# A change to a kernel

A Trainium2 kernel in Tile for eight cores. Each change is traced through the code before it is run; then its result is given, and at the end why.

## The inputs

From the reference program:

~~~python
kernel_name = 'mk_adaln_d1_jaxref_r8_443441'
~~~

The reference program's inputs, by name, type and shape, before any split over the cores:

~~~text
L0_attn_hidden_states: bfloat16 [8, 512, 128]
L0_attn_Wq: bfloat16 [128, 1024]
L0_attn_Wk: bfloat16 [128, 1024]
L0_attn_Wv: bfloat16 [128, 1024]
L0_attn_Wo: bfloat16 [1024, 128]
L0_attn_rel_bias: bfloat16 [32, 16]
L0_ffn_Wg: bfloat16 [8, 128]
L0_ffn_W1: bfloat16 [8, 352, 128]
L0_ffn_W2: bfloat16 [8, 352, 128]
L0_ffn_W3: bfloat16 [8, 128, 352]
L0_c: bfloat16 [8, 128]
L0_wmod: bfloat16 [128, 768]
~~~

## The kernel

This version passes the check below.

~~~python
import ml_dtypes
import numpy as np
from concourse import mybir
import concourse.bass as bass
F = mybir.dt.float32
FR = mybir.dt.float32r
BF = mybir.dt.bfloat16
U32 = mybir.dt.uint32
A = mybir.AluOpType
AF = mybir.ActivationFunctionType
AX = mybir.AxisListType
S, D, H, DK, E, HID = 512, 128, 16, 64, 8, 352
NB, MAXD = 32, 128
SHIFT = 20.0
NEARW = 474
H0 = (0, 128, 224)
GL = 601
RL = 1023
def input_shard_spec():
    ax = ("core_a", "core_b", "hbm")
    return {"L0_attn_hidden_states": (ax, None, None), "L0_c": (ax, None)}
def _bucket(rp):
    rp = np.asarray(rp)
    nb = NB // 2
    ret = (rp > 0).astype(np.int32) * nb
    a = np.abs(rp)
    me = nb // 2
    f = np.maximum(a, 1).astype(np.float32)
    large = me + (np.log(f / np.float32(me)) / np.float32(np.log(MAXD / me)) * np.float32(nb - me)).astype(np.int32)
    large = np.minimum(large, nb - 1)
    return ret + np.where(a < me, a, large)
def _consts():
    n = np.arange(GL)
    oh = np.zeros((NB, GL), np.float32)
    oh[_bucket(383 - n), n] += 1.0
    oh[15] -= 1.0
    dl = np.zeros((NB, 128), np.float32)
    dl[31] += 1.0
    dl[15] -= 1.0
    rel = np.concatenate([oh, dl], 1)
    sel = np.zeros((E, E, 128), np.float32)
    for e in range(E):
        sel[e, e] = 1.0
    return rel, sel.reshape(E, E * 128), np.eye(128, dtype=np.float32)
EBW = {
    0: {0: (0, 218), 1: (0, 256), 2: (0, 256), 3: None},
    1: {0: None, 1: (0, 90), 2: (0, 218), 3: (0, 256)},
}
def kernel(tc, ins, outs):
    nc = tc.nc
    rel_np, sel_np, eye_np = _consts()
    rel_d = nc.inline_tensor(rel_np.astype(ml_dtypes.bfloat16), name="c_rel")
    eye_d = nc.inline_tensor(eye_np, name="c_eye")
    rel2 = np.zeros((NB, RL), np.float32)
    rel2[_bucket(S - 1 - np.arange(RL)), np.arange(RL)] = 1.0
    rel2_d = nc.inline_tensor(rel2, name="c_rel2")
    bex = nc.dram_tensor("bias_rows", [8, 2, 128, RL - 127], F)
    rscr = nc.dram_tensor("r_scratch", [H, RL], F)
    gscr = nc.dram_tensor("g_scratch", [H, GL], F)
    x_in, c_in = ins["L0_attn_hidden_states"], ins["L0_c"]
    PE, ACT, DVE, POOL = (
        mybir.EngineType.PE,
        mybir.EngineType.Activation,
        mybir.EngineType.DVE,
        mybir.EngineType.Pool,
    )
    with tc.sbuf_pool(name="sb", bufs=1) as sb, tc.sbuf_pool(name="wk", bufs=1) as wk, tc.sbuf_pool(
        name="nz", bufs=2
    ) as nz, tc.sbuf_pool(name="fw", bufs=3) as fw, tc.psum_pool(
        name="ps", bufs=1
    ) as ps, tc.sbuf_pool(name="ebp", bufs=3) as ebp, tc.sbuf_pool(name="pp", bufs=5) as pp:
        SP = mybir.EngineType.SP
        EVERY = {PE, ACT, DVE, POOL, SP}
        pro = tc.manual_schedule(engines=EVERY)
        pro.__enter__()
        c_b = sb.tile([128, 1], BF, name="c_b")
        nc.scalar.dma_start(c_b[:], c_in[0:1, :].rearrange("o d -> d o"))
        x_b = sb.tile([128, 4, 128], BF, name="x_b")
        nc.sync.dma_start(x_b[:].rearrange("p (h c) d -> p h c d", h=2), x_in[0].rearrange("(h p c) d -> p h c d", h=2, c=2))
        wmod_b = sb.tile([128, 768], BF, name="wmod_b")
        nc.scalar.dma_start(wmod_b[:], ins["L0_wmod"][:, :])
        nc.scalar.preload_act_table_set("silu_and_others")
        eye = sb.tile([128, 128], F, name="eye")
        nc.sync.dma_start(eye[:], eye_d[:, :])
        relc = sb.tile([NB, GL + 128], BF, name="relc")
        nc.gpsimd.dma_start(relc[:], rel_d[:, :])
        rb_b = sb.tile([NB, H], BF, name="rb_b")
        nc.gpsimd.dma_start(rb_b[:], ins["L0_attn_rel_bias"][:, :])
        wq = sb.tile([128, 1024], BF, name="wq")
        nc.sync.dma_start(wq[:], ins["L0_attn_Wq"][:, :])
        wkk = sb.tile([128, 1024], BF, name="wkk")
        nc.sync.dma_start(wkk[:], ins["L0_attn_Wk"][:, :])
        wv = sb.tile([128, 1024], FR, name="wv")
        nc.gpsimd.dma_start(wv[:], ins["L0_attn_Wv"][:, :])
        warm = sb.tile([128, S], BF, name="warm")
        nc.vector.memset(warm[:], 0.0)
        shiftc = sb.tile([128, 1], F, name="shiftc")
        nc.vector.memset(shiftc[:], -SHIFT)
        epsc = sb.tile([128, 1], F, name="epsc")
        nc.vector.memset(epsc[:], 1e-5)
        nhalf = sb.tile([128, 2], F, name="nhalf")
        nc.vector.memset(nhalf[:], -0.5)
        addc = sb.tile([128, 4], F, name="addc")
        nc.vector.memset(addc[:, 0:4:2], 0.0)
        nc.vector.memset(addc[:, 1:4:2], 1.0)
        vt = sb.tile([128, 4, 8, 3, 64], FR, name="vt")
        nc.gpsimd.memset(vt[:, :, :, 1, :].bitcast(F), 1.0)
        iot = sb.tile([128, 2, E], F, name="iot")
        for e in range(E):
            nc.gpsimd.memset(iot[:, :, e], float(e))
        modv = sb.tile([128, 4], F, name="modv")
        gB = sb.tile([128, 128], F, name="gB")
        gB0 = sb.tile([128, 128], F, name="gB0")
        clow = sb.tile([128, H], F, name="clow")
        ot = sb.tile([128, 8, S], FR, name="ot")
        x2 = sb.tile([128, 4, 128], F, name="x2")
        def gtile(shape, name, dt=F):
            return ps.tile(shape, dt, name=name, tag="g", bufs=3)
        def htile(h, shape, name):
            return ps.tile(shape, F, name=name, tag="m") if h else gtile(shape, name)
        wps = ps.tile([128, S], F, name="wps", tag="m")
        def warmup(n):
            for _ in range(n):
                nc.tensor.matmul(wps[:], warm[:, 0:128], warm[:], start=True, stop=True)
        def filler(n, t=None):
            t = t or ps.tile([128, S], F, name="fil", tag="m")
            for _ in range(n):
                nc.tensor.matmul(t[:], warm[:, 0:128], warm[:], start=True, stop=True)
        sc = wk.tile([128, 1], F, name="sc")
        nc.scalar.activation(sc[:], c_b[:], AF.Silu)
        nc.scalar.preload_act_table_set("natural_log_exp_and_others")
        scp = wk.tile([128, 2], BF, name="scp")
        nc.vector.tensor_copy(scp[:, 0:1], sc[:])
        st = wk.tile([128, 4, 6], F, name="st")
        mv = wk.tile([128, 4, 2], F, name="mv")
        for c in range(4):
            nc.vector.bn_stats(st[:, c, :], x_b[:, c, :])
        nc.vector.tensor_tensor(scp[:, 1:2], sc[:], scp[:, 0:1], op=A.subtract)
        for c in range(4):
            nc.vector.bn_aggr(mv[:, c, :], st[:, c, :])
        rs = wk.tile([128, 4], F, name="rs")
        nc.scalar.activation(rs[:], mv[:, :, 1], AF.Ln, bias=epsc[:, 0:1])
        rstd = wk.tile([128, 4], F, name="rstd")
        nc.scalar.activation(rstd[:], rs[:], AF.Exp, scale=-0.5)
        rb = wk.tile([NB, H], F, name="rb")
        nc.vector.tensor_copy(rb[:], rb_b[:])
        warmup(9)
        gsb = wk.tile([H, GL], F, name="gsb")
        halves = ((0, 301), (301, GL))
        gps = [gtile([H, 301], "gps") for _ in halves]
        mp = gtile([128, 512], "mp")
        for n, i in enumerate((0, 1, 3, 4)):
            for k in range(2):
                nc.tensor.matmul(
                    mp[:, n : n + 1], wmod_b[:, i * 128 : (i + 1) * 128], scp[:, k : k + 1], start=(k == 0), stop=(k == 1)
                )
        for g, (lo, hi) in zip(gps, halves):
            nc.tensor.matmul(g[:, 0 : hi - lo], rb_b[:], relc[:, lo:hi], start=True, stop=True)
            nc.scalar.activation(gsb[:, lo:hi], g[:, 0 : hi - lo], AF.Exp)
        nc.sync.dma_start(gscr[:, :], gsb[:])
        xh = wk.tile([128, 4, 128], F, name="xh", tag="xh")
        h32 = wk.tile([128, S], F, name="h32", tag="h32")
        hh = sb.tile([128, S], BF, name="hh")
        hl = sb.tile([128, S], BF, name="hl")
        hhr = sb.tile([128, S], BF, name="hhr")
        hlr = sb.tile([128, S], BF, name="hlr")
        hr = sb.tile([128, S], FR, name="hr")
        hTs = []
        for c in range(4):
            nc.vector.tensor_scalar(xh[:, c, :], x_b[:, c, :], mv[:, c, 0:1], rstd[:, c : c + 1], op0=A.subtract, op1=A.mult)
            if c == 1:
                nc.vector.tensor_tensor(modv[:], mp[:, 0:4], addc[:], op=A.add)
            if c % 2 == 0:
                hTs.append(gtile([128, 256], "hT"))
            nc.tensor.transpose(hTs[-1][:, c % 2 * 128 : c % 2 * 128 + 128], xh[:, c, :], eye[:])
        for h in range(2):
            cols = slice(h * 256, h * 256 + 256)
            nc.scalar.activation(
                h32[:, cols].rearrange("d (p c) -> d c p", c=2),
                hTs[h][:].rearrange("d (c p) -> d c p", c=2),
                AF.Identity,
                bias=modv[:, 0:1],
                scale=modv[:, 1:2],
            )
            nc.vector.tensor_copy(hh[:, cols], h32[:, cols])
            nc.vector.tensor_tensor(hl[:, cols], h32[:, cols], hh[:, cols], op=A.subtract)
        warmup(4)
        nc.scalar.copy(hhr[:], hh[:, ::-1])
        nc.vector.tensor_copy(hlr[:], hl[:, ::-1])
        nc.gpsimd.tensor_copy(hr[:], h32[:, ::-1])
        vtc = sb.tile([128, 2, 8, 2, 64], FR, name="vtc")
        def low_table():
            mp2 = htile(1, [128, H], "mp2")
            nc.tensor.matmul(mp2[:], relc[:, GL : GL + 128], rb_b[:], start=True, stop=True)
            nc.scalar.activation(clow[:], mp2[:], AF.Exp)
            for a in range(2):
                nc.gpsimd.tensor_copy(
                    vtc[:, a, :, 1 - a, :],
                    clow[:].rearrange("p (i a) -> p a i", a=2)[:, a, :].unsqueeze(2).to_broadcast([128, 8, 64]),
                )
        gaT = sb.tile([128, 1], F, name="gaT")
        scB = wk.tile([128, 2, 128], BF, name="scB", tag="scB")
        def gate_rows():
            for k in range(2):
                nc.gpsimd.tensor_copy(scB[:, k, :], scp[:, k : k + 1].to_broadcast([128, 128]))
        def gate_vectors():
            mp3 = gtile([128, 129], "mp3")
            for k in range(2):
                nc.tensor.matmul(
                    mp3[:, 0:128], scB[:, k, :], wmod_b[:, 5 * 128 : 6 * 128], start=(k == 0), stop=(k == 1), skip_group_check=True
                )
            for k in range(2):
                nc.tensor.matmul(
                    mp3[:, 128:129], wmod_b[:, 2 * 128 : 3 * 128], scp[:, k : k + 1], start=False, stop=(k == 1), skip_group_check=True
                )
            sg2 = wk.tile([128, 129], F, name="sg2")
            nc.vector.tensor_scalar(sg2[:], mp3[:], 0.0, 2.0, op0=A.is_ge, op1=A.mult)
            gn_ = wk.tile([128, 129], F, name="gn_")
            nc.vector.tensor_scalar(gn_[:], mp3[:], -1.0, 0.25, op0=A.mult, op1=A.max)
            nc.vector.tensor_tensor(gn_[:], gn_[:], mp3[:], op=A.max)
            nc.vector.scalar_tensor_tensor(gB[:], sg2[:, 0:128], -1.0, gn_[:, 0:128], op0=A.add, op1=A.mult)
            nc.vector.scalar_tensor_tensor(gaT[:], sg2[:, 128:129], -1.0, gn_[:, 128:129], op0=A.add, op1=A.mult)
        def load_eb(i):
            t = ebp.tile([128, 2, NEARW], F, name="eb")
            g0 = gscr[2 * i : 2 * i + 2, :]
            nc.sync.dma_start(t[:], bass.AP(tensor=g0.tensor, offset=g0.offset, ap=[[1, 128], [GL, 2], [1, NEARW]]))
            return t
        wo_b = sb.tile([128, 8, 128], BF, name="wo_b")
        wg_b = sb.tile([E, 128], BF, name="wg_b")
        w3t = sb.tile([128, 3, E, 128], BF, name="w3t")
        w1t = sb.tile([128, E * HID], BF, name="w1t")
        w2t = sb.tile([128, E * HID], BF, name="w2t")
        wo_r = sb.tile([128, 8, 128], FR, name="wo_r")
        wgf = wk.tile([E, 128], F, name="wgf")
        sel8 = wk.tile([8, 4, 2, 64], FR, name="sel8", tag="h32")
        zr = wk.tile([8, 2, 64], F, name="zr")
        def late_loads(n):
            if n == 2:
                nc.sync.dma_start(wo_b[:], ins["L0_attn_Wo"].rearrange("(c p) d -> p c d", p=128))
                nc.sync.dma_start(wg_b[:], ins["L0_ffn_Wg"][:, :])
            if n == 4:
                for u, h0 in enumerate(H0):
                    nc.sync.dma_start_transpose(
                        w3t[:, u, :, :].rearrange("p e d -> p (e d)"),
                        ins["L0_ffn_W3"].rearrange("e d h -> (e d) h")[:, h0 : h0 + 128],
                    )
            if n == 6:
                nc.sync.dma_start_transpose(w1t[:, 0 : E * HID], ins["L0_ffn_W1"].rearrange("e h d -> (e h) d"))
            if n == 8:
                nc.sync.dma_start_transpose(w2t[:, 0 : E * HID], ins["L0_ffn_W2"].rearrange("e h d -> (e h) d"))
        def late_prep(n):
            if n == 2:
                gate_rows()
            if n == 3:
                nc.gpsimd.tensor_copy(wgf[:], wg_b[:])
                nc.gpsimd.memset(onec[:], 1.0)
            if n == 6:
                nc.gpsimd.tensor_copy(gB0[:], gB[:])
                nc.gpsimd.memset(gB0[0 : H0[1] + 128 - H0[2], :], 0.0)
            if n == 12:
                for a in range(2):
                    nc.gpsimd.tensor_copy(
                        sel8[:, :, a, :], eye[0:8, a * 4 : a * 4 + 4].unsqueeze(2).to_broadcast([8, 4, 64])
                    )
            if n == 8:
                nc.gpsimd.tensor_copy(wo_r[:, 0:4, :], wo_b[:, 0:4, :])
            if n == 9:
                nc.gpsimd.tensor_copy(wo_r[:, 4:8, :], wo_b[:, 4:8, :])
        qk_hi = sb.tile([128, 8, 2, S], BF, name="qk_hi")
        qk_lo = sb.tile([128, 8, 2, S], BF, name="qk_lo")
        NQ = S // 2
        def proj_qk(i):
            for m, (w, hs_) in enumerate(((wq, (hh, hl)), (wkk, (hhr, hlr)))):
                pj = gtile([128, S], "prj") if i else psa.tile([128, S], F, name="prj0", tag="sp", bufs=2)
                for n in range(2):
                    nc.tensor.matmul(pj[:], w[:, i * 128 : (i + 1) * 128], hs_[n][:], start=(n == 0), stop=(n == 1))
                nc.scalar.copy(qk_hi[:, i, m, :], pj[:])
                nc.vector.tensor_tensor(qk_lo[:, i, m, :], pj[:], qk_hi[:, i, m, :], op=A.subtract)
        def proj_v(j, half):
            pj = htile(j == 3 and half == 0, [128, S], "prv")
            rev = slice((3 - j) * 128, (4 - j) * 128)
            nc.tensor.matmul(pj[:], hr[:, rev], wv[:, half * 512 : (half + 1) * 512], start=True, stop=True)
            srcv = pj[:].rearrange("p (h u d) -> p h u d", u=2, d=64)
            dst = vt[:, j, half * 4 : half * 4 + 4, 0:3:2, :]
            if j % 2:
                nc.vector.tensor_copy(dst, srcv)
            else:
                nc.scalar.copy(dst, srcv)
            if j == 3:
                hs_ = slice(half * 4, half * 4 + 4)
                for a in range(2):
                    nc.gpsimd.tensor_tensor(
                        vtc[:, a, hs_, a, :],
                        vt[:, 3, hs_, 2 * a, :].bitcast(F),
                        clow[:].rearrange("p (i a) -> p a i", a=2)[:, a, hs_].unsqueeze(2).to_broadcast([128, 4, 64]),
                        op=A.mult,
                    )
        Ps, pvt, ozt = {}, {}, {}
        later = []
        JU = {0: ((0, 1), (2, 3)), 1: ((1, 2), (3, 0))}
        def scores(s, u):
            h, i = s
            q0 = h * NQ
            sp = psa.tile([128, 2, 2, NQ], F, name="sp", tag="sp", bufs=2)
            P = pp.tile([128, 2, 2, NQ], FR, name="P")
            for g, j in enumerate(JU[h][u]):
                for n, (kk, qq) in enumerate(((qk_hi, qk_hi), (qk_lo, qk_hi), (qk_hi, qk_lo))):
                    for a in range(2):
                        r = slice(a * 64, a * 64 + 64)
                        nc.tensor.matmul(
                            sp[:, a, g, :],
                            kk[r, i, 1, (3 - j) * 128 : (4 - j) * 128],
                            qq[r, i, 0, q0 : q0 + NQ],
                            start=(n == 0 and g == 0),
                            stop=(n == 2),
                            skip_group_check=True,
                        )
            nc.scalar.activation(P[:], sp[:], AF.Exp, bias=shiftc[:, 0:1], scale=0.25)
            for g, j in enumerate(JU[h][u]):
                if EBW[h][j]:
                    w = EBW[h][j][1]
                    m0 = q0 - 128 * j + 256
                    args = (P[:, :, g, 0:w], P[:, :, g, 0:w].bitcast(F), ebs[s][:, :, m0 : m0 + w])
                    if (h, j) in ((0, 1), (1, 3)) or (s, j) == ((1, 7), 2):
                        later.append((u, args))
                    else:
                        nc.gpsimd.tensor_tensor(*args, op=A.mult)
            Ps[s, u] = P
        def late_mults(us=(0, 1)):
            for u, args in later:
                if u in us:
                    nc.vector.tensor_tensor(*args, op=A.mult)
            later[:] = [x for x in later if x[0] not in us]
        def pv(s):
            h, i = s
            t = gtile([128, 2, NQ], "pv") if s == SL[15] else ps.tile([128, 2, NQ], F, name="pv", tag="m")
            for u in range(2):
                P = Ps.pop((s, u))
                for g, j in enumerate(JU[h][u]):
                    for a in range(2):
                        nc.tensor.matmul(
                            t[:, a, :],
                            (vtc[:, a, i, :, :] if (h, j) == (0, 3) else vt[:, j, i, a : a + 2, :]).rearrange("p u d -> p (u d)"),
                            P[:, a, g, :],
                            start=(u == 0 and g == 0 and a == 0),
                            stop=(u == 1 and g == 1),
                            skip_group_check=True,
                        )
            pvt[s] = t
        def slot_no(s):
            return s[0] * 8 + s[1]
        def evac(s):
            t = pvt.pop(s)
            k = slot_no(s)
            if k % 2 == 0:
                ozt[k // 2] = nz.tile([128, 2, 2, NQ], F, name="oz", bufs=2)
            oz = ozt[k // 2]
            if k == 15:
                nc.scalar.copy(oz[:, k % 2], t[:])
            else:
                nc.vector.tensor_copy(oz[:, k % 2], t[:])
            for dst in ("zr", "zc") if k >= 14 else ("zc",):
                for a in range(2):
                    z = 64 - a * 64
                    row = oz[z : z + 1, k % 2, a, :].rearrange("o (x y) -> o x y", x=4)
                    if dst == "zr":
                        nc.sync.dma_start(zr[a * 4 : a * 4 + 4, k - 14, :], row)
                    else:
                        nc.sync.dma_start(zc[k * 8 + a * 4 : k * 8 + a * 4 + 4, :], row)
        zris = []
        def recip(k):
            if not zris:
                zris.append(wk.tile([8, 2, 64], FR, name="zri", tag="scB"))
            zri = zris[0]
            with nc.allow_low_precision(reason="fp32r matmul operand"):
                nc.vector.reciprocal(zri[:, k - 14, :], zr[:, k - 14, :])
        def spread(k):
            rz = ps.tile([128, 4, NQ // 4], F, name="rz", tag="m")
            for x in range(4):
                nc.tensor.matmul(
                    rz[:, x, :],
                    sel8[:, x, :, :].rearrange("p a d -> p (a d)"),
                    zris[0][:, k - 14, :],
                    start=(x == 0),
                    stop=True,
                    skip_group_check=True,
                )
            inv = rz[:].rearrange("p x y -> p (x y)")
            if k == 15:
                norm_scale(k, inv)
            else:
                rs14 = nz.tile([128, 2, NQ], F, name="lnz", bufs=2)
                nc.scalar.copy(rs14[:, 0, :], inv)
                norm_scale(k, rs14[:, 0, :], nc.gpsimd)
        def norm_scale(k, rz, eng=None):
            h, i = SL[k]
            oz = ozt[k // 2]
            for a in range(2):
                r = slice(a * 64, a * 64 + 64)
                (eng or nc.vector).tensor_tensor(
                    ot[r, i, h * NQ : (h + 1) * NQ].rearrange("k (c p) -> k p c", c=2),
                    oz[r, k % 2, a, :].rearrange("k (p c) -> k p c", c=2),
                    rz[r, :].rearrange("k (p c) -> k p c", c=2),
                    op=A.mult,
                )
        lnzs = {}
        def norm_ln(k):
            oz = ozt[k // 2]
            lnz = nz.tile([128, 2, NQ], F, name="lnz", bufs=2)
            for a in range(2):
                o, z = a * 64, 64 - a * 64
                nc.scalar.activation(lnz[o : o + 64, :, :], oz[z : z + 64, :, a, :], AF.Ln)
            lnzs[k] = lnz
        def norm_exp(k):
            nc.scalar.activation(lnzs[k][:], lnzs[k][:], AF.Exp, scale=-1.0)
        def norm_pair_scale(k):
            for j in range(2):
                norm_scale(k + j, lnzs[k][:, j, :])
        zc = sb.tile([128, NQ // 4], F, name="zc")
        okz = sb.tile([128, 1], F, name="okz")
        okb = sb.tile([H, 1], F, name="okb")
        onec = sb.tile([128, 1], F, name="onec")
        flag = sb.tile([1, 1], mybir.dt.int32, name="flag")
        def in_range(ok, src, lo, hi, shape, name, tag):
            g1 = wk.tile(shape, F, name=name, tag=tag)
            nc.vector.tensor_scalar(g1[:], src[:], lo, None, op0=A.is_ge)
            nc.vector.scalar_tensor_tensor(g1[:], src[:], hi, g1[:], op0=A.is_le, op1=A.mult)
            nc.vector.tensor_reduce(ok[:], g1[:], axis=AX.X, op=A.min)
        def bias_check():
            in_range(okb, gsb, float(np.exp(-30.0)), float(np.exp(30.0)), [H, GL], "gbs", "xh")
        def z_check():
            in_range(okz, zc, 2.0**-60, 2.0**60, [128, NQ // 4], "gzs", "gzs")
        def z_count():
            t = htile(1, [1, 1], "cnt")
            nc.tensor.matmul(t[:], okz[:], onec[:], start=True, stop=False)
            nc.tensor.matmul(t[:], okb[:], onec[0:H, :], start=False, stop=True)
            nc.vector.tensor_scalar(flag[:], t[:], 128.0 + H - 0.5, None, op0=A.is_lt)
        aos = {}
        def wo_part(h, lo, hi):
            if lo == 0:
                aos[h] = gtile([128, NQ], "ao")
            ao = aos[h]
            for i in range(lo, hi):
                nc.tensor.matmul(ao[:], wo_r[:, i, :], ot[:, i, h * NQ : (h + 1) * NQ], start=(i == 0), stop=(i == 7))
        def wo_done(h):
            ao = aos[h]
            aoT = nz.tile([128, NQ], F, name="tmp", tag="tmp")
            if h:
                nc.scalar.activation(aoT[:], ao[:], AF.Identity, scale=gaT[:, 0:1])
            else:
                nc.vector.tensor_scalar(aoT[:], ao[:], gaT[:, 0:1], None, op0=A.mult)
            aos[h] = aoT
        def wo_mm(h):
            wo_part(h, 0, 8)
            wo_done(h)
        h2f = sb.tile([128, S], F, name="h2f")
        h2b = sb.tile([128, S], BF, name="h2b")
        wgT = wk.tile([128, E], F, name="wgT")
        def wg_prep():
            t = gtile([128, E], "wgp")
            nc.tensor.transpose(t[:], wgf[:], eye[0:E, 0:E])
            nc.vector.tensor_copy(wgT[:], t[:])
        xh2s, lns = {}, {}
        wts = sb.tile([128, 4, E], F, name="wts")
        def ln2_a(h):
            aoT = aos.pop(h)
            cs = slice(2 * h, 2 * h + 2)
            at = htile(h, [128, 2, 128], "at")
            for c in range(2):
                nc.tensor.transpose(at[:, c, :], aoT[:, c * 128 : (c + 1) * 128], eye[:])
            nc.vector.tensor_tensor(x2[:, cs, :], at[:], x_b[:, cs, :], op=A.add)
            st = nz.tile([128, 2, 6], F, name="st2")
            for c in range(2):
                nc.vector.bn_stats(st[:, c, :], x2[:, 2 * h + c, :])
            lns[h] = st
        def ln2_s(h):
            st = lns[h]
            mv = nz.tile([128, 2, 2], F, name="mv2")
            for c in range(2):
                nc.vector.bn_aggr(mv[:, c, :], st[:, c, :])
            rs = nz.tile([128, 2], F, name="rs2")
            nc.vector.tensor_scalar(rs[:], mv[:, :, 1], 1e-5, None, op0=A.add)
            rstd = nz.tile([128, 2], F, name="rstd2")
            lns[h] = (mv, rs, rstd)
        def ln2_r(h, act=False):
            mv, rs, rstd = lns[h]
            if act:
                nc.scalar.activation(rs[:], rs[:], AF.Ln)
                nc.scalar.activation(rstd[:], rs[:], AF.Exp, scale=-0.5)
            else:
                nc.gpsimd.tensor_tensor(rstd[:], rs[:], nhalf[:], op=A.pow)
        def ln2_x(h):
            mv, rs, rstd = lns.pop(h)
            xh2 = nz.tile([128, 2, 128], F, name="xh2", bufs=1)
            for c in range(2):
                nc.vector.tensor_scalar(
                    xh2[:, c, :], x2[:, 2 * h + c, :], mv[:, c, 0:1], rstd[:, c : c + 1], op0=A.subtract, op1=A.mult
                )
            xh2s[h] = xh2
        def ln2_b(h):
            xh2 = xh2s.pop(h)
            t = htile(h, [128, NQ], "hT2")
            for c in range(2):
                nc.tensor.transpose(t[:, c * 128 : (c + 1) * 128], xh2[:, c, :], eye[:])
            hs_ = slice(h * NQ, (h + 1) * NQ)
            if h:
                nc.scalar.activation(h2f[:, hs_], t[:], AF.Identity, bias=modv[:, 2:3], scale=modv[:, 3:4])
            else:
                nc.vector.tensor_scalar(h2f[:, hs_], t[:], modv[:, 3:4], modv[:, 2:3], op0=A.mult, op1=A.add)
            (nc.gpsimd if h else nc.vector).tensor_copy(h2b[:, hs_], h2f[:, hs_])
        rts, rbs = {}, {}
        def router_a(h):
            t = gtile([128, 2, E], "scp2")
            for c in range(2):
                nc.tensor.matmul(
                    t[:, c, :], h2f[:, h * NQ + c * 128 : h * NQ + (c + 1) * 128], wgT[:], start=True, stop=True
                )
            rts[h] = t
        def router_b(h):
            t = rts.pop(h)
            scs = nz.tile([128, 2, E], F, name="scs")
            nc.vector.tensor_copy(scs[:], t[:])
            m8 = nz.tile([128, 2, 8], F, name="m8")
            i8 = nz.tile([128, 2, 8], U32, name="i8")
            for c in range(2):
                nc.vector.max(m8[:, c, :], scs[:, c, :])
            for c in range(2):
                nc.vector.max_index(i8[:, c, :], m8[:, c, :], scs[:, c, :])
            rbs[h] = (scs, i8)
        def router_c(h):
            scs, i8 = rbs.pop(h)
            idf = nz.tile([128, 2, 2], F, name="idf")
            nc.gpsimd.tensor_copy(idf[:], i8[:, :, 0:2])
            mk0 = nz.tile([128, 2, E], F, name="mk0")
            mk1 = nz.tile([128, 2, E], F, name="mk1")
            nc.vector.tensor_tensor(mk0[:], iot[:], idf[:, :, 0:1].to_broadcast([128, 2, E]), op=A.is_equal)
            nc.vector.tensor_tensor(mk1[:], iot[:], idf[:, :, 1:2].to_broadcast([128, 2, E]), op=A.is_equal)
            mk = nz.tile([128, 2, E], F, name="mk")
            nc.gpsimd.tensor_tensor(mk[:], mk0[:], mk1[:], op=A.add)
            nc.gpsimd.tensor_tensor(wts[:, 2 * h : 2 * h + 2, :], mk[:], scs[:], op=A.mult)
        chunks = [(e, u, h0) for e in range(E) for u, h0 in enumerate(H0)]
        sgs, acts, ys = {}, {}, {}
        def gate(h, k):
            fine = (h, k) == (1, 11)
            gt = pf.tile([128, 2, NQ], F, name="gt", tag="gt", bufs=2)
            for n in range(2):
                e, u, h0 = chunks[2 * k + n]
                col = e * HID + h0
                nc.tensor.matmul(
                    gt[:, n, :], w1t[:, col : col + 128], h2b[:, h * NQ : (h + 1) * NQ], start=True, stop=True, skip_group_check=True
                )
            sg = fw.tile([128, 2, NQ], BF, name="sg")
            for n in range(2) if fine else ():
                nc.scalar.activation(sg[:, n, :], gt[:, n, :], AF.Silu)
            if not fine:
                nc.scalar.activation(sg[:], gt[:], AF.Silu)
            sgs[h, k] = sg
        def upm(h, k):
            ut = pf.tile([128, 2, NQ], F, name="ut", tag="ut", bufs=2)
            for n in range(2):
                e, u, h0 = chunks[2 * k + n]
                col = e * HID + h0
                nc.tensor.matmul(
                    ut[:, n, :], w2t[:, col : col + 128], h2b[:, h * NQ : (h + 1) * NQ], start=True, stop=True, skip_group_check=True
                )
            act = fw.tile([128, 2, NQ], BF, name="act")
            sg = sgs.pop((h, k))
            if (h, k) == (1, 11):
                for n in range(2):
                    nc.vector.tensor_tensor(act[:, n, :], ut[:, n, :], sg[:, n, :], op=A.mult)
            else:
                nc.vector.tensor_tensor(act[:], ut[:], sg[:], op=A.mult)
            acts[h, k] = act
        def ymm(h, k):
            act = acts.pop((h, k))
            for n in range(2):
                e, u, h0 = chunks[2 * k + n]
                if u == 0:
                    ys[h] = gtile([128, 2, 128], "y")
                y = ys[h]
                for c in range(2):
                    nc.tensor.matmul(
                        y[:, c, :],
                        act[:, n, c * 128 : (c + 1) * 128],
                        w3t[:, u, e, :],
                        start=(u == 0 and c == 0),
                        stop=(u == 2),
                        skip_group_check=True,
                    )
                if u == 2:
                    combine(h, e, y)
        def combine(h, e, y):
            wt = wts[:, 2 * h : 2 * h + 2, :]
            xs = x2[:, 2 * h : 2 * h + 2, :]
            if e >= E - 2 or (h == 1 and e == 3):
                for c in range(2):
                    nc.vector.scalar_tensor_tensor(
                        mine[:, h, c, :] if e == E - 1 else xs[:, c, :],
                        y[:, c, :],
                        wt[:, c, e : e + 1],
                        xs[:, c, :],
                        op0=A.mult,
                        op1=A.add,
                    )
            else:
                yw = fw.tile([128, 2, 128], F, name="yw")
                for c in range(2):
                    nc.scalar.activation(yw[:, c, :], y[:, c, :], AF.Identity, scale=wt[:, c, e : e + 1])
                nc.gpsimd.tensor_tensor(xs, xs, yw[:], op=A.add)
        def w3_group(u):
            w = w3t[:, u, :, :]
            g = gB0 if u == 2 else gB
            nc.vector.tensor_tensor(w, w, g[:].unsqueeze(1).to_broadcast([128, E, 128]), op=A.mult)
        def slow_attention():
            rt = pp.tile([128, 2, 2, NQ], FR, name="P")
            oh2 = rt[0:NB, :, :, :].rearrange("p a b c -> p (a b c)").bitcast(F)[:, 0:RL]
            nc.sync.dma_start(oh2, rel2_d[:, :])
            gt2 = pp.tile([128, 2, 2, NQ], FR, name="P")
            tb = gt2[0:H, :, :, :].rearrange("p a b c -> p (a b c)").bitcast(F)[:, 0:RL]
            for lo, hi in ((0, 512), (512, RL)):
                t = gtile([H, 512], "rtab")
                nc.tensor.matmul(t[:, 0 : hi - lo], rb[:], oh2[:, lo:hi], start=True, stop=True)
                nc.vector.tensor_copy(tb[:, lo:hi], t[:, 0 : hi - lo])
            nc.sync.dma_start(rscr[:, :], tb)
            r0 = rscr[0:1, :]
            nc.sync.dma_start(
                bex.rearrange("i a p n -> p (i a) n"),
                bass.AP(tensor=r0.tensor, offset=r0.offset, ap=[[1, 128], [RL, H], [1, RL - 127]]),
            )
            with tc.For_i(0, 8, 1) as i:
                vs_t = pp.tile([128, 4, 1, 3, 64], FR, name="P")
                nc.vector.tensor_copy(vs_t[:], vt[:, :, bass.ds(i, 1), :, :].bitcast(F))
                qs_t = pp.tile([128, 2, 1, 2, S], BF, name="P")
                nc.vector.tensor_copy(qs_t[:, 0], qk_hi[:, bass.ds(i, 1), :, :])
                nc.vector.tensor_copy(qs_t[:, 1], qk_lo[:, bass.ds(i, 1), :, :])
                for a in range(2):
                    for c in range(4):
                        slow_block(i, a, c, vs_t, qs_t)
        def slow_block(i, a, c, vs_t, qs_t):
            r = slice(a * 64, a * 64 + 64)
            bt = pp.tile([128, 2, 2, NQ], FR, name="P")
            bias = bt[:, 0, :, :].rearrange("p a b -> p (a b)").bitcast(F)
            sc_t = bt[:, 1, :, :].rearrange("p a b -> p (a b)").bitcast(F)
            pt_t = pp.tile([128, 2, 2, NQ], FR, name="P")
            pT = pt_t[:, 0, :, :].rearrange("p a b -> p (a b)")
            d = bass.ds(i, 1)
            nc.sync.dma_start(bias, bex[d, a, :, 128 * c : 128 * c + S].rearrange("o p n -> (o p) n"))
            t = gtile([128, S], "ssc")
            for n, (kk, qq) in enumerate(((0, 0), (1, 0), (0, 1))):
                nc.tensor.matmul(
                    t[:],
                    qs_t[r, qq, 0, 0, c * 128 : (c + 1) * 128],
                    qs_t[r, kk, 0, 1, :],
                    start=(n == 0),
                    stop=(n == 2),
                )
            nc.vector.scalar_tensor_tensor(sc_t, t[:], 0.25, bias, op0=A.mult, op1=A.add)
            mx = nz.tile([128, 4], F, name="smx")
            nc.vector.tensor_reduce(mx[:, 0:1], sc_t, axis=AX.X, op=A.max)
            nc.vector.tensor_scalar(mx[:, 1:2], mx[:, 0:1], -1.0, None, op0=A.mult)
            nc.scalar.activation(bias, sc_t, AF.Exp, bias=mx[:, 1:2])
            nc.vector.tensor_reduce(mx[:, 2:3], bias, axis=AX.X, op=A.add)
            nc.vector.reciprocal(mx[:, 3:4], mx[:, 2:3])
            nc.vector.tensor_scalar(bias, bias, mx[:, 3:4], None, op0=A.mult)
            tt = gtile([128, 4, 128], "spt")
            for n in range(4):
                nc.tensor.transpose(tt[:, n, :], bias[:, n * 128 : (n + 1) * 128], eye[:])
            nc.vector.tensor_copy(pT, tt[:].rearrange("p a b -> p (a b)"))
            o = gtile([128, 128], "spo")
            for n in range(4):
                nc.tensor.matmul(
                    o[:],
                    vs_t[:, 3 - n, 0, a : a + 2, :].rearrange("p u d -> p (u d)"),
                    pT[:, n * 128 : (n + 1) * 128],
                    start=(n == 0),
                    stop=(n == 3),
                )
            h, lo = c // 2, (c % 2) * 64
            nc.vector.tensor_copy(
                ot[r, d, h * NQ : (h + 1) * NQ].rearrange("k o (c p) -> k (o p) c", c=2)[:, lo : lo + 64, :],
                o[r, :].rearrange("k (p c) -> k p c", c=2),
            )
        mine = sb.tile([128, 2, 2, 128], BF, name="mine")
        def ffn_step(h, k):
            if k + 2 < 12:
                gate(h, k + 2)
                upm(h, k + 2)
            elif (h, k) == (0, 10):
                gate(1, 0)
                upm(1, 0)
            ymm(h, k)
        def slow_ffn():
            with tc.For_i(0, E, 1) as e:
                y = gtile([128, 2, 128], "sy")
                for u, h0 in enumerate(H0):
                    t = pf.tile([128, 2, NQ], F, name="sgt", tag="gt", bufs=2)
                    for n, w in enumerate((w1t, w2t)):
                        nc.tensor.matmul(
                            t[:, n, :],
                            w[:, bass.ds(e * HID + h0, 128)],
                            h2b[:, 0:NQ],
                            start=True,
                            stop=True,
                            skip_group_check=True,
                        )
                    sg = pp.tile([128, 2, NQ], BF, name="P")
                    nc.scalar.activation(sg[:, 0, :], t[:, 0, :], AF.Silu)
                    act = pp.tile([128, 2, NQ], BF, name="P")
                    nc.vector.tensor_tensor(act[:, 0, :], t[:, 1, :], sg[:, 0, :], op=A.mult)
                    for c in range(2):
                        nc.tensor.matmul(
                            y[:, c, :],
                            act[:, 0, c * 128 : (c + 1) * 128],
                            w3t[:, u, bass.ds(e, 1), :].rearrange("p o n -> p (o n)"),
                            start=(u == 0 and c == 0),
                            stop=(u == 2),
                            skip_group_check=True,
                        )
                for c in range(2):
                    nc.vector.scalar_tensor_tensor(
                        x2[:, c, :], y[:, c, :], wts[:, c, bass.ds(e, 1)], x2[:, c, :], op0=A.mult, op1=A.add
                    )
            nc.vector.tensor_copy(mine[:, 0, :, :], x2[:, 0:2, :])
            for k in range(1):
                sg = pp.tile([128, 2, NQ], BF, name="P")
                for n, w in enumerate((w1t, w2t)):
                    t = pf.tile([128, 2, NQ], F, name="sgt", tag="gt", bufs=2)
                    for j in range(2):
                        e, u, h0 = chunks[2 * k + j]
                        nc.tensor.matmul(
                            t[:, j, :], w[:, e * HID + h0 : e * HID + h0 + 128], h2b[:, NQ:], start=True, stop=True, skip_group_check=True
                        )
                    if n == 0:
                        nc.scalar.activation(sg[:], t[:], AF.Silu)
                    else:
                        nc.vector.tensor_tensor(acts[1, k][:], t[:], sg[:], op=A.mult)
        every = [sb.tile([128, 8, 256], BF, name=f"every{h}") for h in range(2)]
        def exchange(h, parts):
            w = 128 // parts
            rows = [slice(i * w, (i + 1) * w) for i in range(parts)]
            with tc.collective(
                replica_groups=[list(range(8))], shared_outs=[every[h][r] for r in rows], sems=parts
            ) as cc:
                for r, recv in zip(rows, cc.sems):
                    cc.remote_dma_broadcast_einops(
                        every[h][r],
                        mine[r, h, :, :].rearrange("p c d -> p (c d)"),
                        remote_sem=recv,
                        repeat="R p f -> S p R f",
                    )
                for n, (r, recv) in enumerate(zip(rows, cc.sems)):
                    cc.wait_inc(recv, 16, acquire=[every[h][r]])
                    (nc.scalar if n % 2 else nc.sync).dma_start(
                        outs[0][:, h * NQ + 2 * r.start : h * NQ + 2 * r.stop, :].rearrange(
                            "r (p c) d -> p r (c d)", c=2
                        ),
                        every[h][r],
                    )
        pro.__exit__(None, None, None)
        SL = [(h, i) for h in range(2) for i in range(8)]
        psa_cm = tc.psum_pool(name="psa", bufs=1)
        psa = psa_cm.__enter__()
        ebs = {}
        dums = wk.tile([128, 1], F, name="dums")
        with tc.manual_schedule(engines={PE, ACT, POOL, SP}):
            ebs[0, 0] = load_eb(0)
            ebs[0, 1] = load_eb(1)
            proj_qk(0)
            low_table()
            for j in range(4):
                proj_v(j, 0)
            proj_qk(1)
            dve = tc.manual_schedule(engines={DVE})
            dve.__enter__()
            for n in range(16):
                s = SL[n]
                if n + 2 < 16:
                    ebs[SL[n + 2]] = load_eb(SL[n + 2][1])
                late_loads(n)
                if n == 15:
                    norm_ln(12)
                    norm_exp(12)
                scores(s, 0)
                scores(s, 1)
                if n == 15:
                    nc.scalar.activation(dums[:], shiftc[:], AF.Silu)
                if n < 6:
                    proj_qk(n + 2)
                if 1 <= n < 5:
                    proj_v(n - 1, 1)
                if n >= 1:
                    pv(SL[n - 1])
                    if n == 15:
                        router_a(0)
                        filler(6, gtile([128, S], "fil"))
                    evac(SL[n - 1])
                    if n == 15:
                        late_mults((0,))
                        router_b(0)
                        late_mults()
                        router_c(0)
                late_prep(n)
                late_mults()
                if n == 14:
                    ln2_b(0)
                if 3 <= n < 14 and n % 2:
                    norm_ln(n - 3)
                if 4 <= n < 15 and n % 2 == 0:
                    norm_exp(n - 4)
                    norm_pair_scale(n - 4)
                if n == 2:
                    bias_check()
                if n == 5:
                    gate_vectors()
                if n in (7, 10, 11):
                    w3_group((7, 10, 11).index(n))
                if n == 9:
                    wg_prep()
                if n == 11:
                    wo_mm(0)
                if n == 12:
                    ln2_a(0)
                    ln2_s(0)
                if n == 13:
                    ln2_r(0, True)
                    ln2_x(0)
            psa_cm.__exit__(None, None, None)
            pf_cm = tc.psum_pool(name="pf", bufs=1)
            pf = pf_cm.__enter__()
            for m in range(2):
                gate(0, m)
            pv(SL[15])
            for m in range(2):
                upm(0, m)
            recip(14)
            evac(SL[15])
            for j in range(2):
                norm_scale(12 + j, lnzs[12][:, j, :], nc.gpsimd)
            for k in range(12):
                if k == 2:
                    recip(15)
                ffn_step(0, k)
                if k == 0:
                    wo_part(1, 0, 4)
                if k == 1:
                    spread(14)
                if k == 2:
                    wo_part(1, 4, 6)
                    spread(15)
                if k == 4:
                    wo_part(1, 6, 8)
                    wo_done(1)
                if k == 5:
                    ln2_a(1)
                    ln2_s(1)
                    ln2_r(1)
                if k == 6:
                    filler(1)
                    ln2_x(1)
                if k == 7:
                    filler(1)
                    ln2_b(1)
                if k == 8:
                    z_check()
                if k == 10:
                    z_count()
            filler(4, gtile([128, S], "fil"))
            unsafe = nc.values_load(flag[0:1, 0:1], min_val=0, max_val=1)
            dve.__exit__(None, None, None)
            with tc.If(unsafe > 0):
                slow_attention()
                for h in range(2):
                    wo_mm(h)
                    ln2_a(h)
                    ln2_s(h)
                    ln2_r(h)
                    ln2_x(h)
                    ln2_b(h)
                router_a(0)
                router_b(0)
                router_c(0)
                nc.scalar.preload_act_table_set("silu_and_others")
                slow_ffn()
            exchange(0, 1)
            with tc.manual_schedule(engines={DVE}):
                gate(1, 1)
                router_a(1)
                router_b(1)
                upm(1, 1)
                router_c(1)
                for k in range(12):
                    ffn_step(1, k)
            exchange(1, 4)
        pf_cm.__exit__(None, None, None)
~~~

## The check

Each version is built for the chip and then run in the instruction-level simulator with its race detector on. The run must end, and the outputs must be finite and agree with the reference within bounds. A version can fail by a data race, a semaphore race, a deadlock, NaN or inf, wrong values, a read of memory that it has not written, or a refusal by the build. The simulator fills memory that was never written with NaN and refuses most reads of bytes that still belong to an earlier tile. Tile gives a tile its slot at its first write; tiles of one tag take their slots in the order in which the code first writes them, while other ready work may be reordered; a deadlock over slots is found when the kernel is built. The race detector takes semaphore waits and drains, with what follows from them, as order. Queue order serves between TensorE's matmuls and transposes, except in the row-tile case below; on another engine it does not order a compute instruction's write after an earlier compute instruction's read, whatever the distance. It also counts as data races, when nothing orders them, two engines on one PSUM bank and 32-partition quadrant, reads included; two matmuls from different row tiles of one tiling mode into one bank and quadrant; and two Pool instructions in which different Q7 cores both read or both write the same 16 partitions, the cores being counted from each operand's start partition. A wait on an engine's compute instruction covers its earlier compute instructions. Most reads of SBUF or PSUM bytes last written under another tensor's name are refused, padding included.

## Change 1, to the kernel above

~~~diff
--- before.py
+++ after.py
@@ -91,7 +91,6 @@
         wkk = sb.tile([128, 1024], BF, name="wkk")
         nc.sync.dma_start(wkk[:], ins["L0_attn_Wk"][:, :])
         wv = sb.tile([128, 1024], FR, name="wv")
-        nc.gpsimd.dma_start(wv[:], ins["L0_attn_Wv"][:, :])
         warm = sb.tile([128, S], BF, name="warm")
         nc.vector.memset(warm[:], 0.0)
         shiftc = sb.tile([128, 1], F, name="shiftc")
@@ -108,6 +107,8 @@
         iot = sb.tile([128, 2, E], F, name="iot")
         for e in range(E):
             nc.gpsimd.memset(iot[:, :, e], float(e))
+        for n in range(2):
+            nc.gpsimd.dma_start(wv[:, n * 512 : n * 512 + 512], ins["L0_attn_Wv"][:, n * 512 : n * 512 + 512])
         modv = sb.tile([128, 4], F, name="modv")
         gB = sb.tile([128, 128], F, name="gB")
         gB0 = sb.tile([128, 128], F, name="gB0")
@@ -133,60 +134,75 @@
         nc.vector.tensor_copy(scp[:, 0:1], sc[:])
         st = wk.tile([128, 4, 6], F, name="st")
         mv = wk.tile([128, 4, 2], F, name="mv")
-        for c in range(4):
-            nc.vector.bn_stats(st[:, c, :], x_b[:, c, :])
-        nc.vector.tensor_tensor(scp[:, 1:2], sc[:], scp[:, 0:1], op=A.subtract)
-        for c in range(4):
-            nc.vector.bn_aggr(mv[:, c, :], st[:, c, :])
-        rs = wk.tile([128, 4], F, name="rs")
-        nc.scalar.activation(rs[:], mv[:, :, 1], AF.Ln, bias=epsc[:, 0:1])
         rstd = wk.tile([128, 4], F, name="rstd")
-        nc.scalar.activation(rstd[:], rs[:], AF.Exp, scale=-0.5)
+        xh = wk.tile([128, 4, 128], F, name="xh", tag="xh")
+        def norm1(h, lo=False):
+            for c in (2 * h, 2 * h + 1):
+                nc.vector.bn_stats(st[:, c, :], x_b[:, c, :])
+            if lo:
+                nc.vector.tensor_tensor(scp[:, 1:2], sc[:], scp[:, 0:1], op=A.subtract)
+            for c in (2 * h, 2 * h + 1):
+                nc.vector.bn_aggr(mv[:, c, :], st[:, c, :])
+            cs = slice(2 * h, 2 * h + 2)
+            nc.vector.scalar_tensor_tensor(
+                rstd[:, cs], mv[:, cs, 1], 1e-5, nhalf[:, 0:2], op0=A.add, op1=A.pow
+            )
+        def apply1(h):
+            for c in (2 * h, 2 * h + 1):
+                nc.vector.tensor_scalar(
+                    xh[:, c, :], x_b[:, c, :], mv[:, c, 0:1], rstd[:, c : c + 1], op0=A.subtract, op1=A.mult
+                )
         rb = wk.tile([NB, H], F, name="rb")
-        nc.vector.tensor_copy(rb[:], rb_b[:])
         warmup(9)
         gsb = wk.tile([H, GL], F, name="gsb")
         halves = ((0, 301), (301, GL))
-        gps = [gtile([H, 301], "gps") for _ in halves]
         mp = gtile([128, 512], "mp")
-        for n, i in enumerate((0, 1, 3, 4)):
-            for k in range(2):
-                nc.tensor.matmul(
-                    mp[:, n : n + 1], wmod_b[:, i * 128 : (i + 1) * 128], scp[:, k : k + 1], start=(k == 0), stop=(k == 1)
-                )
-        for g, (lo, hi) in zip(gps, halves):
-            nc.tensor.matmul(g[:, 0 : hi - lo], rb_b[:], relc[:, lo:hi], start=True, stop=True)
-            nc.scalar.activation(gsb[:, lo:hi], g[:, 0 : hi - lo], AF.Exp)
-        nc.sync.dma_start(gscr[:, :], gsb[:])
-        xh = wk.tile([128, 4, 128], F, name="xh", tag="xh")
         h32 = wk.tile([128, S], F, name="h32", tag="h32")
         hh = sb.tile([128, S], BF, name="hh")
         hl = sb.tile([128, S], BF, name="hl")
         hhr = sb.tile([128, S], BF, name="hhr")
         hlr = sb.tile([128, S], BF, name="hlr")
         hr = sb.tile([128, S], FR, name="hr")
-        hTs = []
-        for c in range(4):
-            nc.vector.tensor_scalar(xh[:, c, :], x_b[:, c, :], mv[:, c, 0:1], rstd[:, c : c + 1], op0=A.subtract, op1=A.mult)
-            if c == 1:
+        norm1(0, True)
+        apply1(0)
+        for n, i in enumerate((0, 1, 3, 4)):
+            for k in range(2):
+                nc.tensor.matmul(
+                    mp[:, n : n + 1], wmod_b[:, i * 128 : (i + 1) * 128], scp[:, k : k + 1], start=(k == 0), stop=(k == 1)
+                )
+        for h in range(2):
+            if h:
+                norm1(1)
                 nc.vector.tensor_tensor(modv[:], mp[:, 0:4], addc[:], op=A.add)
-            if c % 2 == 0:
-                hTs.append(gtile([128, 256], "hT"))
-            nc.tensor.transpose(hTs[-1][:, c % 2 * 128 : c % 2 * 128 + 128], xh[:, c, :], eye[:])
-        for h in range(2):
+                apply1(1)
+            hT = gtile([128, 256], "hT")
+            for c in range(2):
+                nc.tensor.transpose(hT[:, c * 128 : c * 128 + 128], xh[:, 2 * h + c, :], eye[:])
+            if h == 0:
+                lo, hi = halves[0]
+                g = gtile([H, 301], "gps")
+            else:
+                lo, hi = halves[1]
+                g = ps.tile([H, 301], F, name="gps", tag="m")
+            nc.tensor.matmul(g[:, 0 : hi - lo], rb_b[:], relc[:, lo:hi], start=True, stop=True)
+            nc.scalar.activation(gsb[:, lo:hi], g[:, 0 : hi - lo], AF.Exp)
             cols = slice(h * 256, h * 256 + 256)
             nc.scalar.activation(
                 h32[:, cols].rearrange("d (p c) -> d c p", c=2),
-                hTs[h][:].rearrange("d (c p) -> d c p", c=2),
+                hT[:].rearrange("d (c p) -> d c p", c=2),
                 AF.Identity,
                 bias=modv[:, 0:1],
                 scale=modv[:, 1:2],
             )
+        nc.sync.dma_start(gscr[:, :], gsb[:])
+        for h in range(2):
+            cols = slice(h * 256, h * 256 + 256)
             nc.vector.tensor_copy(hh[:, cols], h32[:, cols])
             nc.vector.tensor_tensor(hl[:, cols], h32[:, cols], hh[:, cols], op=A.subtract)
         warmup(4)
         nc.scalar.copy(hhr[:], hh[:, ::-1])
         nc.vector.tensor_copy(hlr[:], hl[:, ::-1])
+        nc.vector.tensor_copy(rb[:], rb_b[:])
         nc.gpsimd.tensor_copy(hr[:], h32[:, ::-1])
         vtc = sb.tile([128, 2, 8, 2, 64], FR, name="vtc")
         def low_table():
~~~

### Trace

1. Hunks in order.
 - Hunk 1 removes the single `wv` load on the Pool queue.
 - Hunk 2 puts it back after the `iot` memsets as two loads of 512 columns each.
 - Hunk 3, first part: the four-chunk statistics and the Ln/Exp `rstd` become `norm1(h, lo)` and `apply1(h)`, with a DVE add-then-pow. `rs` goes and `xh` is allocated earlier.
 - - Hunk 3, middle: the `gps` pair, the transposes and the `h32` activations become one loop over h. `hT` and the first `gps` use tag "g" (3 buffers); the second `gps` uses tag "m" (1 buffer).
 - Hunk 3, end: the `modv` write moves under `if h:`, the `gscr` store follows the loop, the `hh`/`hl` code gets a loop of its own, and `rb` is copied after `hlr`.

2. `wv`. Do the two loads cover the tile? n=0 writes columns 0 to 511 and n=1 writes 512 to 1023, together the whole [128, 1024]. The source name and the Pool queue are unchanged, so a float32r destination stays on the software descriptor path, which the Trainium skill's DMA page requires for a cast. The first reader is `proj_v`, after `pro.__exit__`, and Tile derives its wait from the tile. Covered.

3. `norm1(0, True)`. `bn_stats` writes `st` chunks 0 and 1; `scp[:, 1:2]` is written from `sc` and `scp[:, 0:1]`, both earlier; `bn_aggr` writes `mv` chunks 0 and 1. The new operation reads `mv[:, 0:2, 1]`, shape [128, 2], and `nhalf[:, 0:2]`, memset to -0.5 earlier, and writes `rstd[:, 0:2]`. The value is (var + 1e-5)^-0.5, the same as exp(-0.5 ln(var + eps)). All operands are SBUF tiles starting at partition 0, so no two inputs lie in different quadrants. `norm1(1)` does columns 2 and 3 before `apply1(1)`. `epsc` is now written without a reader, which is harmless.

4. The `mp` matmuls. Columns 0 to 3 are written by k=0 with start and k=1 with stop, and each column finishes before the next one starts. Clearing the bank's bits between columns leaves the finished data in place. `scp` is fully written by `norm1(0, True)` beforehand. This agrees with the old arithmetic.

5. Tag "g", three slots. First writes in order: `mp`, `hT` (h=0), `gps` (h=0), `hT` (h=1). The fourth needs a slot that one of these three has given back; the last reader of `mp` is `nc.vector.tensor_tensor(modv[:], mp[:, 0:4], addc[:], op=A.add)`. In the h=1 trip that line precedes the transposes, and DVE reaches it after `norm1(1)`. By itself this tag raises no PE-order cycle.

6. Who writes `modv` before its first read? Trip h=0 skips `if h:`, transposes into `hT`, runs `gps`, then issues the `h32` activation with `bias=modv[:, 0:1]` and `scale=modv[:, 1:2]`. The only write of `modv` anywhere is the line under `if h:`, in trip h=1. In code order the h=0 activation therefore reads a tile that nothing has written, where the old code wrote it at c == 1, ahead of both activations. Tile records the later write as a write after that read, so no dependency brings the write forward. A slot comes only at the first write, so at this read `modv` has no slot at all. If a builder accepted this, the simulator would meet, in bias and scale for the first 256 columns, a read of memory that the kernel has not written. This is a real fault; how the builder itself treats a read before the slot exists is not in the printed lines.

7. Tag "m", one slot. `wps = ps.tile([128, S], F, name="wps", tag="m")` takes it at the first matmul of `warmup(9)`. In trip h=1 the new line `g = ps.tile([H, 301], F, name="gps", tag="m")` asks for the same tag, and its first write is the `gps` matmul on PE. Is `wps` finished by then? No: `warmup(4)` still stands after the `hh`/`hl` loop and writes the same tile object through `nc.tensor.matmul(wps[:], ...)`. A release depends on all accessors of a tile, so `wps` is released only after those four later matmuls.

8. Can PE run `warmup(4)` ahead of the `gps` matmul? The section is under `pro = tc.manual_schedule(engines=EVERY)`, which lists PE and closes well after both, so PE takes them in written order. The order on PE is: nine warm-ups, `mp`, h=0 transposes, `gps` 0, h=1 transposes, `gps` 1, four warm-ups. `gps` 1 waits for the slot of `wps`; the slot waits for the four warm-ups; those stand behind `gps` 1 on the same engine. That is a closed cycle over one buffer. In the old code both `gps` tiles had tag "g", and the next "m" tile after `wps` was `mp2` in `low_table`, following `warmup(4)`.

9. Does step 6 add to the cycle? The h=0 activation on ACT needs `modv` to have a slot, the slot is given at the DVE write, and that write comes after the read as a write-after-read. If the scheduler makes the read wait for a slot, this is a second circular wait. If it places the tile anyway, the cycle of step 8 remains.

10. Remaining places. `gsb` has columns 0 to 300 written at h=0 and 301 to 600 at h=1, and the `gscr` store follows both. `rb` is first read in `slow_attention`, long after its new position. `hh` and `hl` read `h32` after both halves are written. Nothing further here.

11. Weighing. Two faults stand: `modv` is read before its only write, and `gps` on tag "m" waits for `wps`, which is used again later on PE. The slot cycle holds for every timing, because PE order is fixed and the tag has one buffer, and it is found when the kernel is built. The unwritten read shows only in a simulator run that the build would not reach, unless the builder objects to the read while the code is being traced. The forecast is a deadlock over the "m" slot, with the read of unwritten `modv` as the rival.

Verdict before the run: it deadlocks (chance of passing: 2 in 100).

### Result

The version deadlocked.

~~~text
concourse.bass_interp.DeadlockException: Deadlock detected!
Tile gps_227 (needed by I-228, InstMatmult from kernel.py::187) is waiting for a slot of tag 'm' of pool 'ps' (bufs=1); all of that tag's slots are held by wps_165.
If the tiles on a line above must be live at the same time, raise bufs= for their tag or give some of them another tag.
Core 0, ins I-229, InstActivation from kernel.py::188 deadlocked waiting for instruction I-228, InstMatmult from kernel.py::187 to complete in instruction I-229
Core 0, ins I-230, InstActivation from kernel.py::190 deadlocked waiting for instruction I-229, InstActivation from kernel.py::188 to start in instruction I-230
Core 0, ins I-231, InstDMACopy from kernel.py::197 deadlocked waiting for instruction I-229, InstActivation from kernel.py::188 to complete in instruction I-231
Core 0, ins I-234, InstTensorCopy from kernel.py::200 deadlocked waiting for instruction I-230, InstActivation from kernel.py::190 to complete in instruction I-234
Core 0, ins I-235, InstTensorTensor from kernel.py::201 deadlocked waiting for instruction I-230, InstActivation from kernel.py::190 to complete in instruction I-235
Core 0, ins I-235, InstTensorTensor from kernel.py::201 deadlocked waiting for instruction I-234, InstTensorCopy from kernel.py::200 to complete in instruction I-235
Core 0, ins I-236, InstMatmult from kernel.py::125 deadlocked waiting for instruction I-228, InstMatmult from kernel.py::187 to start in instruction I-236
Core 0, ins I-237, InstMatmult from kernel.py::125 deadlocked waiting for instruction I-236, InstMatmult from kernel.py::125 to start in instruction I-237
Core 0, ins I-238, InstMatmult from kernel.py::125 deadlocked waiting for instruction I-237, InstMatmult from kernel.py::125 to start in instruction I-238
Core 0, ins I-239, InstMatmult from kernel.py::125 deadlocked waiting for instruction I-238, InstMatmult f
~~~

## Trying a fix

Step 8 found it: gps_227, needed by I-228 at line 187, waits for tag 'm' (bufs=1), held by wps_165; I-236 at line 125 waits behind I-228. The last warm-ups need their own tile. Step 6's `modv` write must also precede the h=0 activation. The message is cut at I-239.

~~~diff
--- before.py
+++ after.py
@@ -171,8 +171,8 @@
                     mp[:, n : n + 1], wmod_b[:, i * 128 : (i + 1) * 128], scp[:, k : k + 1], start=(k == 0), stop=(k == 1)
                 )
+        norm1(1)
+        nc.vector.tensor_tensor(modv[:], mp[:, 0:4], addc[:], op=A.add)
         for h in range(2):
             if h:
-                norm1(1)
-                nc.vector.tensor_tensor(modv[:], mp[:, 0:4], addc[:], op=A.add)
                 apply1(1)
             hT = gtile([128, 256], "hT")
@@ -200,5 +200,5 @@
             nc.vector.tensor_copy(hh[:, cols], h32[:, cols])
             nc.vector.tensor_tensor(hl[:, cols], h32[:, cols], hh[:, cols], op=A.subtract)
-        warmup(4)
+        filler(4)
         nc.scalar.copy(hhr[:], hh[:, ::-1])
         nc.vector.tensor_copy(hlr[:], hl[:, ::-1])
~~~

`wps` now ends with `warmup(9)`; `gps` follows it on tag "m", then `fil`, then `mp2`, with no tile used again after a later one. `modv` is written before both activations, and DVE keeps its order `norm1(1)`, `modv`, `apply1(1)`. The PSUM total is unchanged. The remaining risk is a fault that the deadlock hid, such as the DVE power or the split `wv` load; both look sound. Chance of passing: 88 in 100.

The patched version stopped with an error in the simulator.

~~~text
concourse.bass_interp.WorkerFailure: Worker process crashed during simulation: 1 (exit code 1), 2 (exit code 1), 3 (exit code 1), 4 (exit code 1), 5 (exit code 1), 6 (exit code 1), 7 (exit code 1), 8 (exit code 1)
Worker 1 raised NotImplementedError: DVE TensorScalarPtr wait:S[DVE_88]>=12 out=[dt.float32@rstd_173_set:[[4, 128], [1, 2]]] in=[dt.float32@mv_172_set+1:[[8, 128], [2, 2]], 0.00001, dt.float32@nhalf_141_set:[[2, 128], [1, 2]]] op0=AluOpType.add reverse0=False op1=AluOpType.pow reverse1=False apply_transpose=False is_tensor_scalar_addr=False is_scalar_tensor_tensor=True is_tensor_tensor_scan=False negate_second_output=False  update:S[DVE_88]++1 layer=timed_kernel: pow has no VectorE implementation on trn2 (neuron-cc rejects it); use GpSimd
(The other workers' errors are in this exception's `raised`, and on stderr.)
~~~

### A second try, on top of the first

The first fault is gone: the run is past the build's slot deadlock, and another fault that it hid now shows. Worker 1 names a DVE instruction with out rstd_173, inputs mv_172, 0.00001 and nhalf_141, op0 add and op1 pow, and says that pow has no VectorE implementation on trn2. The other seven workers' texts are not printed; likely they are the same. The line is `nc.vector.scalar_tensor_tensor` in `norm1`, which change 1 put in place of the Ln/Exp pair. Step 3 of the trace checked its value and its partitions but not its engine. A repair has to take the power off VectorE. `ln2_r` already does so with `nc.gpsimd.tensor_tensor`, `nhalf` and `A.pow`, after an add on DVE. The same split keeps the change's aim; no other printed `A.pow` runs on DVE.

~~~diff
--- before.py
+++ after.py
@@ -145,7 +145,6 @@
                 nc.vector.bn_aggr(mv[:, c, :], st[:, c, :])
             cs = slice(2 * h, 2 * h + 2)
-            nc.vector.scalar_tensor_tensor(
-                rstd[:, cs], mv[:, cs, 1], 1e-5, nhalf[:, 0:2], op0=A.add, op1=A.pow
-            )
+            nc.vector.tensor_scalar(rstd[:, cs], mv[:, cs, 1], 1e-5, None, op0=A.add)
+            nc.gpsimd.tensor_tensor(rstd[:, cs], rstd[:, cs], nhalf[:], op=A.pow)
         def apply1(h):
             for c in (2 * h, 2 * h + 1):
~~~

Both operations now have the forms that `ln2_s` and `ln2_r` use on [128, 2] operands. The power works in place, element by element, so each Q7 core keeps its own partitions. DVE waits for Pool before `apply1`, while Pool's earlier memsets and `wv` loads wait for nothing on DVE, so no cycle arises. No tile is added. The new risk is a further fault in a part of the run not yet reached. Chance of passing: 90 in 100.

The patched version passed the check.

The run confirms the three edits together, in the check; the patched version was not run on a chip. The slot cycle and the VectorE power are cured. No run tested the `modv` move alone. Try 1's "need their own tile" is too strong: `gps` on tag "g" would free the slot too. Given up are the fused power on DVE, which now waits for Pool, and warm-ups free of the second Exp. `epsc` stays unread.

## Why change 1 failed

A tile gives its slot back only after its last accessor, and PE keeps the written order under `tc.manual_schedule(engines=EVERY)`. So on a tag with one buffer, when both are on PE, the old tile's last use has to precede the new tile's first write. Before the change both `gps` tiles had tag "g", and the next printed "m" tile, `mp2`, came after `warmup(4)`.

With `filler(4)`, `wps` ends at `warmup(9)` and each later "m" tile follows the last use of the one before.

The second fault has a rule of its own: on trn2 the power operation has no VectorE implementation, as the second run's message says, and belongs on GpSimd. The old Ln and Exp pair on ScalarE kept `rstd` clear of it. The patch adds on DVE and takes the power on Pool.

A third fault is mended beside these: a tile's only write has to stand before its first read in code order. The old code wrote `modv` at c == 1, ahead of both activations.

On a chip. The build stops while the instructions are being ordered, so no program exists and nothing reaches a chip.

The trace in hindsight. Steps 7 and 8 decided the first run, and they hold.

Step 3 checked the new operation's value and partitions but not whether its engine has the power. That was a further fault, so step 11's count of two was one short. The slot deadlock hid it until the second run.

Step 6's fault is real in the printed code. The patched version does not have it, since it writes `modv` before the loop. No message mentions it, and what that read alone would have produced was not run. Step 9 left open whether it forms another circular wait. The first message indicates that it does not: I-229, later on ACT than that read, waits only for I-228, and I-232 and I-233, the `hh` and `hl` operations on the first half of `h32`, are not listed as stuck. Steps 6 and 9 rested partly on unprinted builder behaviour, and said so.

To carry over. When a tile is moved to a tag with bufs=1 under a manual schedule, find the last use of the tile that holds the slot, on whichever engine it runs, and check that it does not wait, through engine order or data, for the new tile's first write. When an operation is moved to another engine, check also that the engine has it.
